# A change to a kernel

A Trainium2 kernel in Tile for eight cores. Each change is traced through the code before it is run; then its result is given, and at the end why.

## The inputs

From the reference program:

~~~python
kernel_name = 'mk_macaron_d1_jaxref_r8_fc11b5'
_drawn_inputs = setup_float32
def setup_float32(seed: int=0):
    np.random.seed(seed)
    _w = jnp.asarray
    def _L0_attn_setup():
        import math
        import jax, jax.numpy as jnp
        import numpy as np
        EMBED_DIM = 128
        NUM_HEADS = 16
        HEAD_DIM = EMBED_DIM // NUM_HEADS
        def _xavier(key, fan_in, fan_out):
            lim = math.sqrt(6.0 / (fan_in + fan_out))
            return jax.random.uniform(key, (fan_out, fan_in), jnp.float32, -lim, lim)
        key = jax.random.key(0)
        kx, kq, kk, kv, ko = jax.random.split(key, 5)
        B, L = (4, 256)
        x = jax.random.normal(kx, (B, L, EMBED_DIM), jnp.float32)
        return {'x': x, 'wq': _xavier(kq, EMBED_DIM, EMBED_DIM), 'bq': jnp.zeros((EMBED_DIM,), jnp.float32), 'wk': _xavier(kk, EMBED_DIM, EMBED_DIM), 'bk': jnp.zeros((EMBED_DIM,), jnp.float32), 'wv': _xavier(kv, EMBED_DIM, EMBED_DIM), 'bv': jnp.zeros((EMBED_DIM,), jnp.float32), 'wo': _xavier(ko, EMBED_DIM, EMBED_DIM), 'bo': jnp.zeros((EMBED_DIM,), jnp.float32)}
    _L0_attn_in = _L0_attn_setup()
    def _L0_ffn_setup():
        import jax, jax.numpy as jnp
        import numpy as np
        EMB = 128
        FF = 4 * EMB
        def _ternary(w):
            scale = jnp.maximum(jnp.mean(jnp.abs(w)), 1e-08)
            w_t = jnp.clip(jnp.round(w / scale), -1.0, 1.0)
            return w + jax.lax.stop_gradient(w_t - w)
        key = jax.random.key(0)
        kx, k1, k2, kb1, kb2 = jax.random.split(key, 5)
        x = jax.random.normal(kx, (4, 256, EMB), dtype=jnp.float32)
        lim1 = 1.0 / np.sqrt(EMB)
        lim2 = 1.0 / np.sqrt(FF)
        W1 = jax.random.uniform(k1, (FF, EMB), jnp.float32, -lim1, lim1)
        b1 = jax.random.uniform(kb1, (FF,), jnp.float32, -lim1, lim1)
        W2 = jax.random.uniform(k2, (EMB, FF), jnp.float32, -lim2, lim2)
        b2 = jax.random.uniform(kb2, (EMB,), jnp.float32, -lim2, lim2)
        return {'x': x, 'W1': W1, 'b1': b1, 'W2': W2, 'b2': b2}
    _L0_ffn_in = _L0_ffn_setup()
    _d = {'L0_attn_x': _L0_attn_in['x'], 'L0_attn_wq': _L0_attn_in['wq'], 'L0_attn_bq': _L0_attn_in['bq'], 'L0_attn_wk': _L0_attn_in['wk'], 'L0_attn_bk': _L0_attn_in['bk'], 'L0_attn_wv': _L0_attn_in['wv'], 'L0_attn_bv': _L0_attn_in['bv'], 'L0_attn_wo': _L0_attn_in['wo'], 'L0_attn_bo': _L0_attn_in['bo'], 'L0_ffn_W1': _L0_ffn_in['W1'], 'L0_ffn_b1': _L0_ffn_in['b1'], 'L0_ffn_W2': _L0_ffn_in['W2'], 'L0_ffn_b2': _L0_ffn_in['b2']}
    _x0 = _d['L0_attn_x']
    _d['L0_attn_x'] = jax.random.normal(jax.random.fold_in(jax.random.key(0), 1), (16, 512, 128), dtype=_x0.dtype)
    del _x0
    return _d
def setup_float32(seed=0):
    import zlib
    import numpy as np
    out = dict(_drawn_inputs(seed))
    spreads = {'L0_attn_bq': (0.0, 0.8),
     'L0_attn_bk': (0.0, 2.0),
     'L0_attn_bv': (0.0, 0.8),
     'L0_attn_bo': (0.0, 2.0)}
    factors = {'L0_attn_wq': 8.0,
     'L0_attn_wk': 8.0,
     'L0_attn_wv': 8.0,
     'L0_attn_wo': 8.0,
     'L0_ffn_b1': 8.0,
     'L0_ffn_b2': 64.0}
    for name, (base, spread) in spreads.items():
        noise = np.random.default_rng([zlib.crc32(name.encode()), seed]).standard_normal(out[name].shape)
        drawn = base * np.exp(spread * noise) if base else spread * noise
        out[name] = jnp.asarray(drawn.astype(out[name].dtype))
    for name, factor in factors.items():
        out[name] = (out[name] * factor).astype(out[name].dtype)
    return out
def setup_inputs():
    return {k: jnp.asarray(v).astype(jnp.bfloat16) for k, v in setup_float32(0).items()}
~~~

## The kernel

This version passes the check below.

~~~python
import concourse.bass as bass
import concourse.tile as tile
from concourse import mybir
from concourse.masks import make_identity
F32 = mybir.dt.float32
F16 = mybir.dt.float16
U32 = mybir.dt.uint32
I32 = mybir.dt.int32
U16 = mybir.dt.uint16
BF16 = mybir.dt.bfloat16
ALU = mybir.AluOpType
ACT = mybir.ActivationFunctionType
AX = mybir.AxisListType
MS = 64.0
SHIFT = 70.0
ZMAX = 1e33
def input_shard_spec():
    return {"L0_attn_x": (("core_a", "core_b", "hbm"), None, None)}
def kernel(tc, ins, outs):
    nc = tc.nc
    x, out = ins["L0_attn_x"], outs[0]
    NB = x.shape[0]
    E = mybir.EngineType
    with (
        tc.tile_pool(name="const", bufs=1) as cp,
        tc.tile_pool(name="work", bufs=2) as wp,
        tc.tile_pool(name="pp", bufs=7) as pp,
        tc.tile_pool(name="psS", bufs=2, space=bass.MemoryType.PSUM) as psS,
        tc.tile_pool(name="psM", bufs=3, space=bass.MemoryType.PSUM) as psM,
        tc.manual_schedule(engines={E.PE, E.Activation, E.DVE, E.Pool}),
    ):
        xin = [cp.tile([128, 4, 128], BF16, name=f"xin{b}") for b in range(NB)]
        xv = [x[b].rearrange("(p c) d -> p c d", c=4) for b in range(NB)]
        w1 = cp.tile([128, 4, 128], BF16, name="w1")
        w2 = cp.tile([128, 512], BF16, name="w2")
        wl = {n: cp.tile([128, 128], BF16, name=n) for n in ("wq", "wk", "wv", "wo")}
        b1b = cp.tile([128, 4], BF16, name="b1b")
        b2b = cp.tile([128, 128], BF16, name="b2b")
        bob = cp.tile([128, 128], BF16, name="bob")
        brow = cp.tile([1, 1, 128], BF16, name="brow")
        bvc = cp.tile([128, 1], BF16, name="bvc")
        nc.scalar.dma_start(out=w1[:], in_=ins["L0_ffn_W1"].rearrange("(p c) d -> p c d", c=4))
        nc.sync.dma_start(out=xin[0][:], in_=xv[0])
        nc.sync.dma_start(out=w2[:], in_=ins["L0_ffn_W2"][:, :])
        nc.scalar.preload_act_table_set("gelu_and_others")
        nc.scalar.dma_start(out=xin[1][:], in_=xv[1])
        nc.sync.dma_start(out=b1b[:], in_=ins["L0_ffn_b1"].rearrange("(p c) -> p c", c=4))
        nc.sync.dma_start(out=b2b[:], in_=ins["L0_ffn_b2"][:].partition_broadcast(128))
        for n in ("wk", "wq", "wv", "wo"):
            nc.sync.dma_start(out=wl[n][:], in_=ins["L0_attn_" + n][:, :])
        nc.sync.dma_start(out=brow[:, 0, :], in_=ins["L0_attn_bq"].rearrange("(o e) -> o e", o=1))
        nc.sync.dma_start(out=bvc[:], in_=ins["L0_attn_bv"].rearrange("(e o) -> e o", o=1))
        nc.sync.dma_start(out=bob[:], in_=ins["L0_attn_bo"][:].partition_broadcast(128))
        wz = cp.tile([128, 512], BF16, name="wz")
        nc.vector.memset(wz[:].bitcast(U32), 0)
        def warm(n, pool=psM):
            pw = pool.tile([128, 512], F32, tag="A" if pool is psM else "S", name="pw")
            for _ in range(n):
                nc.tensor.matmul(out=pw[:], lhsT=wz[:, 0:128], rhs=wz[:], start=True, stop=True)
        idb = cp.tile([128, 128], BF16, name="idb")
        make_identity(nc, idb[:])
        nhalf = cp.tile([128, 4], F32, name="nhalf")
        nc.gpsimd.memset(nhalf[:], -0.5)
        wqk = cp.tile([128, 2, 2, 8, 16], BF16, name="wqk")
        nc.vector.memset(wqk[:].rearrange("p a g j i -> p (a g j i)").bitcast(U32), 0)
        nmax = []
        for i in range(2):
            t = cp.tile([128, 2, 16, 16], BF16, name=f"nmax{i}")
            nc.vector.memset(t[:].rearrange("p a h i -> p (a h i)").bitcast(U32), 0)
            nmax.append(t)
        onesf = cp.tile([128, 128], F32, name="onesf")
        nc.vector.memset(onesf[:], 1.0 / 65536.0)
        c256 = cp.tile([128, 128], BF16, name="c256")
        nc.vector.memset(c256[:], 1.0 / 256.0)
        c128 = cp.tile([128, 128], BF16, name="c128")
        nc.vector.memset(c128[:], 1.0 / 128.0)
        browp = cp.tile([1, 3, 16, 16], F16, name="browp")
        nc.vector.memset(browp[:].rearrange("p a h i -> p (a h i)").bitcast(U32), 0)
        idh = cp.tile([128, 128], F16, name="idh")
        nc.gpsimd.tensor_copy(out=idh[:], in_=idb[:])
        vx = cp.tile([128, NB * 16, 4, 9], F16, name="vx")
        nc.gpsimd.memset(vx[:, :, :, 8:9], 1.0)
        kt = []
        for b in range(NB):
            t = cp.tile([128, 4, 16, 16], F16, name=f"kt{b}")
            nc.gpsimd.memset(t[:].rearrange("p c h i -> p (c h i)").bitcast(U32), 0)
            kt.append(t)
        negm = cp.tile([128, 1], F16, name="negm")
        nc.gpsimd.memset(negm[:], -1.0 / 512.0)
        def stats(st, xs, c):
            nc.vector.bn_stats(out=st[:, c, :], in_=xs[:, c, :])
        def rstd(mv, st, rs, c0, n):
            variance(mv, st, rs, c0, n)
            power(rs, c0, n)
        def variance(mv, st, rs, c0, n):
            for c in range(c0, c0 + n):
                nc.vector.bn_aggr(out=mv[:, c, :], in_=st[:, c, :])
            nc.vector.tensor_scalar(out=rs[:, c0 : c0 + n], in0=mv[:, c0 : c0 + n, 1], scalar1=1e-5, scalar2=None, op0=ALU.add)
        def power(rs, c0, n):
            nc.gpsimd.tensor_tensor(out=rs[:, c0 : c0 + n], in0=rs[:, c0 : c0 + n], in1=nhalf[:, :n], op=ALU.pow)
        def ln_tiles(n, tag):
            return [wp.tile([128, n, k] if k else [128, n], F32, tag=f"{tag}{nm}", name=nm) for nm, k in (("st", 6), ("mv", 2), ("rs", 0))]
        def ln_stats(xs, n, tag):
            st, mv, rs = ln_tiles(n, tag)
            for c0 in range(0, n, 2):
                stats(st, xs, c0)
                stats(st, xs, c0 + 1)
                rstd(mv, st, rs, c0, 2)
            return mv, rs
        def normalize(xs, n, tag, mv, rs, eng):
            xn = wp.tile([128, n, 128], F16, tag=tag + "xn", name="xn")
            for c in range(n):
                eng.tensor_scalar(out=xn[:, c, :], in0=xs[:, c, :], scalar1=mv[:, c, 0:1], scalar2=rs[:, c : c + 1],
                                  op0=ALU.subtract, op1=ALU.mult)
            return xn
        def turn(xn, n):
            ptt = psM.tile([128, n, 128], F16, tag="A", name="ptt")
            for c in range(n):
                nc.tensor.transpose(ptt[:, c, :], xn[:, c, :], idh[:])
            return ptt
        def ln_apply(xs, n, tag, mv, rs, xT=None):
            ptt = turn(normalize(xs, n, tag, mv, rs, nc.vector), n)
            if xT is None:
                xT = cp.tile([128, n, 128], F16, name=tag + "xT")
            nc.vector.tensor_copy(out=xT[:], in_=ptt[:])
            return xT
        def begin_hidden(n):
            return [begin_pair(n, c0) for c0 in (0, 2)]
        def begin_pair(n, c0):
            pair = psS.tile([128, 2, 512 if n > 2 else n * 128], F32, tag="S", name="ph")
            ph = pair[:, :, : n * 128]
            w = 1 if n > 2 else 2
            for c in range(0, 2, w):
                nc.tensor.matmul(out=ph[:, c : c + w, :], lhsT=b1T[:], rhs=idb[0:4, c0 + c : c0 + c + w].unsqueeze(2).to_broadcast([4, w, n * 128]),
                                 start=True, stop=False)
            return ph
        def hidden(xT, n, tag, phs=None):
            hs = wp.tile([128, 4, n, 128], F16, tag=tag + "h", name="hs")
            for c0 in (0, 2):
                yield hidden_pair(xT, n, hs, c0, phs[c0 // 2] if phs else begin_pair(n, c0))
        def hidden_pair(xT, n, hs, c0, ph=None):
            biased = ph is not None
            if not biased:
                pair = psS.tile([128, 2, 512 if n > 2 else n * 128], F32, tag="S", name="ph")
                ph = pair[:, :, : n * 128]
            for c in range(2):
                nc.tensor.matmul(out=ph[:, c, :], lhsT=w1T[:, c0 + c, :], rhs=xT.rearrange("p n t -> p (n t)"), start=not biased, stop=(not biased or c == 1 or n > 2))
            if biased:
                nc.scalar.activation(out=hs[:, c0 : c0 + 2].rearrange("p c n t -> p c (n t)"), in_=ph, func=ACT.Gelu)
            else:
                for c in range(2):
                    nc.scalar.activation(out=hs[:, c0 + c].rearrange("p n t -> p (n t)"), in_=ph[:, c, :], func=ACT.Gelu, bias=b1f[:, c0 + c : c0 + c + 1])
            return hs
        def hidden_b(xT, n, tag):
            hs = wp.tile([128, 4, n, 128], F16, tag=tag + "h", name="hs")
            for c0 in (0, 2):
                yield hidden_pair(xT, n, hs, c0)
        def all_of(gen):
            r = None
            for r in gen:
                pass
            return r
        def project_out(hs, n, py, resid):
            nc.tensor.matmul(out=py[:], lhsT=c256[:], rhs=b2b[:].unsqueeze(1).to_broadcast([128, n, 128]), start=True, stop=False)
            if resid is not None:
                nc.tensor.matmul(out=py[:], lhsT=idb[:], rhs=resid, start=False, stop=False)
            yield
            for c in range(4):
                for t in range(n):
                    nc.tensor.matmul(out=py[:, t, :], lhsT=hs[:, c, t, :], rhs=w2T[:, c, :], start=False, stop=(c == 3 and t == n - 1))
                yield
        wsum = cp.tile([128, 2], F32, name="wsum")
        thr = cp.tile([128, 2], F32, name="thr")
        nthr = cp.tile([128, 2], F32, name="nthr")
        def tern_sum(w, i, name):
            junk = cp.tile([128, 512], BF16, name=name + "j")
            nc.scalar.activation(out=junk[:], in_=w, func=ACT.Abs, accum_out=wsum[:, i : i + 1])
            pm = psM.tile([128, 512], F32, tag="A", name="pm")
            nc.tensor.matmul(out=pm[:, 0:1], lhsT=onesf[:], rhs=wsum[:, i : i + 1], start=True, stop=True)
            return pm
        def tern_cut(w, i, val, name, pm, between=None):
            nc.vector.tensor_scalar(out=thr[:, i : i + 1], in0=pm[:, 0:1], scalar1=1e-8, scalar2=0.5, op0=ALU.max, op1=ALU.mult)
            nc.vector.tensor_scalar(out=nthr[:, i : i + 1], in0=thr[:, i : i + 1], scalar1=-1.0, scalar2=None, op0=ALU.mult)
            pos = cp.tile([128, 512], BF16, name=name + "p")
            nc.vector.tensor_scalar(out=pos[:], in0=w, scalar1=thr[:, i : i + 1], scalar2=val, op0=ALU.is_gt, op1=ALU.mult)
            if between is not None:
                between()
            neg = cp.tile([128, 512], BF16, name=name + "n")
            nc.vector.tensor_scalar(out=neg[:], in0=w, scalar1=nthr[:, i : i + 1], scalar2=val, op0=ALU.is_lt, op1=ALU.mult)
            t = cp.tile([128, 512], BF16, name=name + "t")
            nc.vector.tensor_tensor(out=t[:], in0=pos[:], in1=neg[:], op=ALU.subtract)
            return t
        w1f = w1[:].rearrange("p c d -> p (c d)")
        warm(7)
        mv0, rs0 = ln_stats(xin[0], 4, "l10")
        pm1 = tern_sum(w1f, 0, "t1")
        warm(2)
        pm2 = tern_sum(w2[:], 1, "t2")
        warm(3)
        b1f = cp.tile([128, 4], F32, name="b1f")
        nc.gpsimd.tensor_copy(out=b1f[:], in_=b1b[:])
        xn0 = wp.tile([128, 4, 128], F16, tag="l10xn", name="xn")
        nmr = cp.tile([128, 4], F32, name="nmr")
        def apply0(c0):
            nc.vector.scalar_tensor_tensor(out=nmr[:, c0 : c0 + 2], in0=mv0[:, c0 : c0 + 2, 0], scalar=-1.0, in1=rs0[:, c0 : c0 + 2], op0=ALU.mult, op1=ALU.mult)
            for c in range(c0, c0 + 2):
                nc.scalar.activation(out=xn0[:, c, :], in_=xin[0][:, c, :], func=ACT.Identity, scale=rs0[:, c : c + 1], bias=nmr[:, c : c + 1])
        st1, mv1, rs1 = ln_tiles(4, "l11")
        stats(st1, xin[1], 0)
        stats(st1, xin[1], 1)
        apply0(0)
        stats(st1, xin[1], 2)
        stats(st1, xin[1], 3)
        t1 = tern_cut(w1f, 0, 1.0, "t1", pm1, lambda: apply0(2))
        w1T = cp.tile([128, 4, 128], F16, name="w1T")
        pt = psM.tile([128, 4, 128], BF16, tag="A", name="pt1")
        for c in range(4):
            nc.tensor.transpose(pt[:, c, :], t1[:, c * 128 : (c + 1) * 128], idb[:])
        nc.scalar.copy(out=w1T[:], in_=pt[:])
        ptt = turn(xn0, 4)
        xT1 = [cp.tile([128, 4, 128], F16, name=f"l1{b}xT") for b in range(NB)]
        nc.vector.tensor_copy(out=xT1[0][:], in_=ptt[:])
        rstd(mv1, st1, rs1, 0, 4)
        ids = cp.tile([128, 128], BF16, name="ids")
        nc.gpsimd.tensor_scalar(out=ids[:], in0=idb[:], scalar1=1.0 / MS, scalar2=0.0, op0=ALU.mult, op1=ALU.add)
        one1 = cp.tile([1, 1], F16, name="one1")
        nc.gpsimd.memset(one1[:], 1.0)
        nc.gpsimd.memset(browp[:, 1, :, 8:9], MS)
        nc.gpsimd.memset(browp[:, 2, :, 8:9], -SHIFT / MS)
        nc.gpsimd.tensor_scalar(out=browp[:, 0, :, 0:8], in0=brow[:, 0, :].rearrange("p (h i) -> p h i", h=16),
                                scalar1=0.25, scalar2=0.0, op0=ALU.mult, op1=ALU.add)
        bvb = cp.tile([128, 128], BF16, name="bvb")
        nc.gpsimd.tensor_copy(out=bvb[:], in_=bvc[:].to_broadcast([128, 128]))
        hs0 = all_of(hidden_b(xT1[0][:], 4, "f"))
        t2 = tern_cut(w2[:], 1, 0.5, "t2", pm2)
        p3 = psM.tile([128, 4, 128], BF16, tag="A", name="pt3")
        for i, n in enumerate(("wq", "wk", "wv", "wo")):
            nc.tensor.transpose(p3[:, i, :], wl[n][:], idb[:])
        py0 = psM.tile([128, 4, 128], F32, tag="po", bufs=1, name="py0")
        out0 = project_out(hs0, 4, py0, xin[0][:])
        next(out0)
        w2T = cp.tile([128, 4, 128], F16, name="w2T")
        pt = psM.tile([128, 4, 128], BF16, tag="A", name="pt2")
        t2v = t2[:].rearrange("d (p c) -> d c p", c=4)
        for c in range(4):
            nc.tensor.transpose(pt[:, c, :], t2v[:, c, :], idb[:])
        xn1 = wp.tile([128, 4, 128], F16, tag="l11xn", name="xn")
        def apply1(c0):
            for c in range(c0, c0 + 2):
                nc.vector.tensor_scalar(out=xn1[:, c, :], in0=xin[1][:, c, :], scalar1=mv1[:, c, 0:1], scalar2=rs1[:, c : c + 1], op0=ALU.subtract, op1=ALU.mult)
        apply1(0)
        nc.vector.tensor_copy(out=w2T[:], in_=pt[:])
        apply1(2)
        next(out0)
        next(out0)
        ptt = turn(xn1, 4)
        nc.vector.tensor_copy(out=xT1[1][:], in_=ptt[:])
        next(out0)
        next(out0)
        hs1 = all_of(hidden_b(xT1[1][:], 4, "f"))
        pb = psM.tile([128, 512], F32, tag="A", name="pb")
        for i in range(3):
            for g in range(2):
                nc.tensor.matmul(out=pb[:, i * 2 + g : i * 2 + g + 1], lhsT=browp[:, i, g * 8 : g * 8 + 8, :].rearrange("p j i -> p (j i)"),
                                 rhs=one1[:], start=True, stop=True)
        ptb = psM.tile([4, 128], BF16, tag="A", name="ptb")
        nc.tensor.transpose(ptb[:], b1b[:], idb[:])
        b1T = cp.tile([4, 128], BF16, name="b1T")
        mv, rs = ln_stats(py0, 4, "l20")
        for i in range(2):
            nc.vector.tensor_scalar(
                out=wqk[:, i, :, :, 0:8],
                in0=p3[:, i, :].rearrange("p (g j i) -> p g j i", g=2, j=8),
                scalar1=0.25 if i == 0 else 1.0, scalar2=None, op0=ALU.mult,
            )
        wkvo = cp.tile([128, 3, 128], BF16, name="wkvo")
        nc.vector.tensor_copy(out=wkvo[:], in_=p3[:, 1:4, :])
        bqk = cp.tile([128, 6], F32, name="bqk")
        nc.vector.tensor_copy(out=bqk[:], in_=pb[:, 0:6])
        mask = cp.tile([128, 8], F32, name="mask")
        nc.vector.tensor_reduce(out=mask[:], in_=idb[:].rearrange("p (j i) -> p j i", j=8), axis=AX.X, op=ALU.add)
        nc.vector.tensor_copy(out=b1T[:], in_=ptb[:])
        nc.scalar.preload_act_table_set("exp_and_others")
        xn = normalize(py0, 4, "l20", mv, rs, nc.vector)
        x1 = [cp.tile([128, 4, 128], F32, name=f"x1_{b}") for b in range(NB)]
        nc.scalar.copy(out=x1[0][:], in_=py0[:])
        py1 = psM.tile([128, 4, 128], F32, tag="A", name="py1")
        all_of(project_out(hs1, 4, py1, xin[1][:]))
        nc.scalar.copy(out=x1[1][:], in_=py1[:])
        kT = [cp.tile([128, 2, 512], F16, name=f"k{b}") for b in range(NB)]
        kBD = cp.tile([128, NB * 16, 512], F16, name="kBD")
        kS = cp.tile([128, NB * 16, 64], F16, name="kS")
        qA = cp.tile([128, NB * 2, 512], F16, name="qA")
        xTs = [cp.tile([128, 4, 128], F16, name=f"xT2{b}") for b in range(NB)]
        xTc = [cp.tile([128, 4, 128], F16, name=f"xTc{b}") for b in range(NB)]
        def center(b, xn, nxh=None):
            pm = psM.tile([128, 512], F32, tag="A", name="pmean")
            for c in range(4):
                nc.tensor.matmul(out=pm[:, 0:1], lhsT=xn[:, c, :], rhs=negm[:], start=(c == 0), stop=(c == 3))
            if nxh is not None:
                nc.vector.tensor_copy(out=nxh[:], in_=pm[:, 0:1])
            nxb = wp.tile([128, 1], F32, tag="nxb", name="nxb")
            nc.vector.tensor_copy(out=nxb[:], in_=pm[:, 0:1])
            return nxb
        def project(b, i, g, on_act):
            dst = (qA[:, 2 * b + g, :], kT[b][:, g, :])[i]
            src = (xTs, xTc)[i][b]
            pq = psM.tile([128, 512], F32, tag="A", name="pq")
            nc.tensor.matmul(out=pq[:], lhsT=wqk[:, i, g].rearrange("p j i -> p (j i)"),
                             rhs=src[:].rearrange("p n t -> p (n t)"), start=True, stop=True)
            bias = bqk[:, i * 2 + g : i * 2 + g + 1]
            if on_act:
                nc.scalar.activation(out=dst, in_=pq[:], func=ACT.Identity, bias=bias)
            else:
                nc.vector.tensor_scalar(out=dst, in0=pq[:], scalar1=bias, scalar2=None, op0=ALU.add)
        def spread(b, h, eng):
            eng.tensor_scalar(out=kBD[:, 16 * b + h, :], in0=kT[b][:, h // 8, :], scalar1=mask[:, h % 8 : h % 8 + 1], scalar2=0.0, op0=ALU.mult, op1=ALU.add)
        def begin_rows(nxh):
            pk = psM.tile([128, 4, 128], F32, tag="A", name="pk")
            nc.tensor.matmul(out=pk[:], lhsT=nxh[:].to_broadcast([128, 128]), rhs=wkvo[:, 0, :].unsqueeze(1).to_broadcast([128, 4, 128]),
                             start=True, stop=False)
            return pk
        def key_rows(b, pk=None):
            src = xTs[b] if pk is not None else xTc[b]
            first = pk is None
            if first:
                pk = psM.tile([128, 4, 128], F32, tag="A", name="pk")
            for c in range(4):
                nc.tensor.matmul(out=pk[:, c, :], lhsT=src[:, c, :], rhs=wkvo[:, 0, :], start=first, stop=first or c == 3)
            return pk[:].rearrange("p c (h i) -> p c h i", h=16)
        def key_squares(b, sq, src, gs, on_act):
            hs_ = slice(8 * gs[0], 8 * gs[-1] + 8)
            if on_act:
                nc.scalar.activation(out=sq[:, :, hs_, :], in_=src[:, :, hs_, :], func=ACT.Square)
                nc.scalar.copy(out=kt[b][:, :, hs_, 0:8], in_=src[:, :, hs_, :])
            else:
                nc.vector.tensor_copy(out=kt[b][:, :, hs_, 0:8], in_=src[:, :, hs_, :])
                nc.gpsimd.tensor_tensor(out=sq[:, :, hs_, :], in0=kt[b][:, :, hs_, 0:8], in1=kt[b][:, :, hs_, 0:8], op=ALU.mult)
        def select(b, sq, gs):
            nh = 8 * len(gs)
            k = kt[b][:, :, 8 * gs[0] : 8 * gs[0] + nh, :]
            n = wp.tile([128, 4, nh], F32, tag=f"n{nh}", name="n")
            nc.vector.tensor_reduce(out=n[:], in_=sq[:, :, 8 * gs[0] : 8 * gs[0] + nh, :], axis=AX.X, op=ALU.add)
            yield
            m = wp.tile([128, 2, nh], U16, tag=f"m{nh}", name="m")
            nc.vector.tensor_tensor(out=m[:], in0=n[:, 2:4], in1=n[:, 0:2], op=ALU.is_gt)
            n2 = wp.tile([128, 2, nh], F32, tag=f"n2{nh}", name="n2")
            nc.vector.tensor_tensor(out=n2[:], in0=n[:, 2:4], in1=n[:, 0:2], op=ALU.max)
            nc.vector.copy_predicated(out=k[:, 0:2, :, 0:8], mask=m[:].unsqueeze(3).to_broadcast([128, 2, nh, 8]), data=k[:, 2:4, :, 0:8])
            yield
            m2 = wp.tile([128, nh], U16, tag=f"m2{nh}", name="m2")
            nc.vector.tensor_tensor(out=m2[:], in0=n2[:, 1], in1=n2[:, 0], op=ALU.is_gt)
            nc.vector.copy_predicated(out=k[:, 0, :, 0:8], mask=m2[:].unsqueeze(2).to_broadcast([128, nh, 8]), data=k[:, 1, :, 0:8])
            yield
            ptt = psM.tile([128, len(gs), 128], F16, tag="A", name="pks")
            for i in range(len(gs)):
                nc.tensor.transpose(ptt[:, i, :], k[:, 0, 8 * i : 8 * i + 8, :].rearrange("p j i -> p (j i)"), idh[:])
            nc.vector.tensor_copy(out=ks[b][:, gs[0] : gs[0] + len(gs), :], in_=ptt[:].rearrange("p g (k o) -> p g k o", o=2)[:, :, :, 0])
            yield
        ks = [cp.tile([128, 2, 64], F16, name=f"ks{b}") for b in range(NB)]
        ready = set()
        def spread_s(b, h, eng):
            ready.add((b, h))
            eng.tensor_scalar(out=kS[:, 16 * b + h, :], in0=ks[b][:, h // 8, :], scalar1=mask[:, h % 8 : h % 8 + 1], scalar2=0.0, op0=ALU.mult, op1=ALU.add)
        def values(b, on_act):
            pv = psM.tile([128, 4, 128], F32, tag="A", name="pv")
            for c in range(4):
                nc.tensor.matmul(out=pv[:, c, :], lhsT=xTs[b][:, c, :], rhs=wkvo[:, 1, :], start=True, stop=True)
            for c in range(4):
                src = pv[:, c].rearrange("p (h i) -> p h i", h=16)
                dst = vx[:, 16 * b : 16 * b + 16, c, 0:8]
                if on_act:
                    nc.scalar.copy(out=dst, in_=src)
                else:
                    nc.vector.tensor_copy(out=dst, in_=src)
        units = [(0, 0, 2), (0, 2, 2), (1, 0, 2), (1, 2, 1), (1, 3, 1)]
        LAST = units[-1]
        items = [(u, tuple(range(h, h + 2 // u[2]))) for u in units for h in range(0, 16, 2 // u[2])]
        qBt, pos_, Ps = {}, {}, {}
        x2 = {u: cp.tile([128, u[2], 128], F32, name=f"x2{i}") for i, u in enumerate(units)}
        xT3t = [cp.tile([128, 4, 128], F16, name=f"xT3{b}") for b in range(NB)]
        xT3 = {(b, c0, n): xT3t[b][:, c0 : c0 + n, :] for b, c0, n in units}
        zmax = cp.tile([128, len(units)], F32, name="zmax")
        def search(u, h, w):
            b, c0, n = u
            nm = nmax[units.index(u) % 2]
            for qc in range(n):
                c = c0 + qc
                pa = psM.tile([128, w, 64], F32, tag="A", name="pa")
                nc.tensor.matmul(out=pa[:], lhsT=qA[:, 2 * b + h // 8, c * 128 : c * 128 + 128], rhs=kS[:, 16 * b + h : 16 * b + h + w, :], start=True, stop=True)
                nc.vector.tensor_reduce(out=nm[:, qc, h : h + w, 8], in_=pa[:], axis=AX.X, op=ALU.max, negate=True)
        def shifted(u, g, heads):
            b, c0, n = u
            nm = nmax[units.index(u) % 2]
            pq = psM.tile([128, n * 128], F32, tag="A", name="pqB")
            for qc in range(n):
                nc.tensor.matmul(out=pq[:, qc * 128 : qc * 128 + 128], lhsT=nm[:, qc, 8 * g : 8 * g + 8, :].rearrange("p j i -> p (j i)"),
                                 rhs=ids[:], start=True, stop=True)
            t = wp.tile([128, n * 128], F16, tag="qB", bufs=4, name="qB")
            nc.vector.scalar_tensor_tensor(out=t[:], in0=pq[:], scalar=bqk[:, 4 + g : 5 + g], in1=qA[:, 2 * b + g, c0 * 128 : (c0 + n) * 128],
                                           op0=ALU.add, op1=ALU.add)
            for h in heads:
                qBt[u, h] = t
        def scores(u, hs_):
            b, c0, n = u
            s = psS.tile([128, len(hs_), 4, n * 128], F32, tag="S", name="s")
            for i, h in enumerate(hs_):
                for kc in range(4):
                    nc.tensor.matmul(out=s[:, i, kc, :], lhsT=kBD[:, 16 * b + h, kc * 128 : kc * 128 + 128], rhs=qBt[u, h][:], start=True, stop=True)
            P = pp.tile([128, len(hs_), 4, n * 128], BF16, tag="P", name="P")
            nc.scalar.activation(out=P[:], in_=s[:], func=ACT.Exp)
            for i, h in enumerate(hs_):
                Ps[u, h] = P[:, i]
        def weigh(u, hs_):
            b, c0, n = u
            if hs_[0] == 0:
                pos_[u] = psM.tile([128, n, 16, 9], F32, tag="po", bufs=1, name="po")
            for h in hs_:
                for qc in range(n):
                    for kc in range(4):
                        nc.tensor.matmul(out=pos_[u][:, qc, h, :], lhsT=Ps[u, h][:, kc, qc * 128 : qc * 128 + 128],
                                         rhs=vx[:, 16 * b + h, kc, :], start=(kc == 0), stop=(kc == 3))
        def finish(u, po, check, lnt=None):
            b, c0, n = u
            i = units.index(u)
            rz = wp.tile([128, n, 16], F32, tag="rz" if lnt is None else "rzl", name="rz")
            nc.vector.reciprocal(out=rz[:], in_=po[:, :, :, 8])
            on = wp.tile([128, n, 16, 8], F16, tag="on" if lnt is None else "onl", name="on")
            nc.vector.tensor_tensor(out=on[:], in0=po[:, :, :, 0:8], in1=rz[:].unsqueeze(3).to_broadcast([128, n, 16, 8]), op=ALU.mult)
            if check:
                nc.vector.tensor_reduce(out=zmax[:, i : i + 1], in_=po[:, :, :, 8], axis=AX.XY, op=ALU.max)
            yield
            if i < 2:
                yield
            ptt = psM.tile([128, n, 128], F16, tag="A", name="pot")
            for qc in range(n):
                nc.tensor.transpose(ptt[:, qc, :], on[:, qc].rearrange("p h i -> p (h i)"), idh[:])
            oT = wp.tile([128, n, 128], F16, tag="oT" if lnt is None else "oTl", name="oT")
            nc.vector.tensor_copy(out=oT[:], in_=ptt[:])
            yield
            pz = psM.tile([128, n, 128], F32, tag="A", name="pz")
            for qc in range(n):
                nc.tensor.matmul(out=pz[:, qc, :], lhsT=oT[:, qc, :], rhs=wkvo[:, 2, :], start=True, stop=True)
            nc.vector.tensor_tensor(out=x2[u][:], in0=pz[:], in1=x1[b][:, c0 : c0 + n, :], op=ALU.add)
            if lnt is None:
                yield
            st, mv, rs = lnt or ln_tiles(n, "l3")
            for c in range(n):
                stats(st, x2[u], c)
            rstd(mv, st, rs, 0, n)
            yield
            if lnt is None:
                if i < 2:
                    yield
                    yield
                yield
                yield from apply3(u, mv, rs)
        def apply3(u, mv, rs):
            xn = normalize(x2[u], u[2], "l3", mv, rs, nc.vector)
            yield
            if units.index(u) < 3:
                yield
            ptt = turn(xn, u[2])
            nc.vector.tensor_copy(out=xT3[u], in_=ptt[:])
        def prepare(b, xn):
            ptt = turn(xn, 4)
            nc.vector.tensor_copy(out=xTs[b][:], in_=ptt[:])
            yield
            nxb = center(b, xn)
            yield
            nc.vector.tensor_scalar(out=xTc[b][:], in0=xTs[b][:], scalar1=nxb[:, 0:1], scalar2=None, op0=ALU.add)
            yield
            sq = wp.tile([128, 4, 16, 8], F32, tag="sq", name="sq")
            key_squares(b, sq, key_rows(b), (0, 1), False)
            yield
            project(b, 1, 0, False)
            yield
            later = list(range(16))
            def key():
                if later:
                    spread(b, later.pop(0), nc.gpsimd)
            t = select(b, sq, (0, 1))
            next(t)
            key()
            yield
            project(b, 1, 1, True)
            key()
            yield
            next(t)
            next(t)
            key()
            yield
            key()
            yield
            next(t)
            key()
            yield
            project(b, 0, 0, False)
            for h in range(4):
                spread_s(b, h, nc.gpsimd)
            yield
            for h in range(4, 8):
                spread_s(b, h, nc.gpsimd)
            key()
            yield
            key()
            yield
            project(b, 0, 1, False)
            key()
            yield
            small = list(range(8, 16))
            while small or later:
                for h in small[:2]:
                    spread_s(b, h, nc.gpsimd)
                del small[:2]
                key()
                yield
                if len(later) == 5:
                    values(b, False)
        nm2 = cp.tile([128, 4, 8, 16], BF16, name="nm2")
        nc.gpsimd.memset(nm2[:].rearrange("p c h i -> p (c h i)").bitcast(U32), 0)
        def redo(us, lnt):
            pall = cp.tile([128, NB * 16, 4, 9], F32, name="pall")
            qs = cp.tile([128, 512], F16, name="qs")
            qc_ = cp.tile([128, 512], F16, name="qc_")
            kc_ = cp.tile([128, 512], F16, name="kc_")
            vc = cp.tile([128, 4, 9], F16, name="vc")
            mx = cp.tile([128, 4], BF16, name="mx")
            Pr = cp.tile([128, 4, 512], BF16, name="Pr")
            bs = sorted({u[0] for u in us})
            with tc.For_i(2 * bs[0], 2 * bs[-1] + 2, 1) as bg:
                nc.vector.tensor_copy(out=qc_[:], in_=qA[:, bass.ds(bg, 1), :].rearrange("p o k -> p (o k)"))
                with tc.For_i(0, 8, 1) as j:
                    nc.vector.tensor_copy(out=kc_[:], in_=kBD[:, bass.ds(bg * 8 + j, 1), :].rearrange("p o k -> p (o k)"))
                    for qc in range(4):
                        pa = psM.tile([128, 512], F32, tag="A", name="ra")
                        nc.tensor.matmul(out=pa[:], lhsT=qc_[:, qc * 128 : qc * 128 + 128], rhs=kc_[:], start=True, stop=True)
                        nc.vector.tensor_reduce(out=mx[:, qc : qc + 1], in_=pa[:], axis=AX.X, op=ALU.max, negate=True)
                    nc.vector.tensor_copy(out=nm2[:, :, bass.ds(j, 1), 8], in_=mx[:].unsqueeze(2))
                pq = psM.tile([128, 512], F32, tag="A", name="rqB")
                for qc in range(4):
                    nc.tensor.matmul(out=pq[:, qc * 128 : qc * 128 + 128], lhsT=nm2[:, qc].rearrange("p j i -> p (j i)"),
                                     rhs=ids[:], start=True, stop=True)
                nc.vector.tensor_tensor(out=qs[:], in0=pq[:], in1=qc_[:], op=ALU.add)
                with tc.For_i(0, 8, 1) as j:
                    nc.vector.tensor_copy(out=kc_[:], in_=kBD[:, bass.ds(bg * 8 + j, 1), :].rearrange("p o k -> p (o k)"))
                    nc.vector.tensor_copy(out=vc[:], in_=vx[:, bass.ds(bg * 8 + j, 1), :, :].rearrange("p o c i -> p (o c) i"))
                    for half in range(2):
                        s = psS.tile([128, 2, 512], F32, tag="S", name="rs")
                        for i in range(2):
                            kc = half * 2 + i
                            nc.tensor.matmul(out=s[:, i, :], lhsT=kc_[:, kc * 128 : kc * 128 + 128], rhs=qs[:], start=True, stop=True)
                        nc.scalar.activation(out=Pr[:, half * 2 : half * 2 + 2, :], in_=s[:], func=ACT.Exp)
                    po = psM.tile([128, 4, 9], F32, tag="A", name="rpo")
                    for qc in range(4):
                        for kc in range(4):
                            nc.tensor.matmul(out=po[:, qc, :], lhsT=Pr[:, kc, qc * 128 : qc * 128 + 128], rhs=vc[:, kc, :],
                                             start=(kc == 0), stop=(kc == 3))
                    nc.vector.tensor_copy(out=pall[:, bass.ds(bg * 8 + j, 1), :, :].rearrange("p o c i -> p (o c) i"), in_=po[:])
            for b, c0, n in us:
                all_of(finish((b, c0, n), pall[:, 16 * b : 16 * b + 16, c0 : c0 + n, :].rearrange("p h c i -> p c h i"), False, lnt))
        def flagged(i, n):
            big = wp.tile([128, n], F32, tag=f"big{i}", name="big")
            nc.vector.tensor_scalar(out=big[:], in0=zmax[:, i : i + n], scalar1=ZMAX, scalar2=None, op0=ALU.is_gt)
            yield
            pf = psM.tile([128, 512], F32, tag="A", name="pf")
            nc.tensor.matmul(out=pf[0:1, 0:n], lhsT=one_col[:], rhs=big[:], start=True, stop=True)
            flag = wp.tile([1, 1], I32, tag=f"flag{i}", name="flag")
            nc.vector.tensor_reduce(out=flag[:], in_=pf[0:1, 0:n], axis=AX.X, op=ALU.max)
            flags[i] = flag
            yield
        flags = {}
        def guard(flag, us, table, lnt=None):
            v = nc.values_load(flag[0:1, 0:1], skip_runtime_bounds_check_because="only compared with zero")
            with tc.If(v > 0, preferred_fallthrough_block=False):
                redo(us, lnt)
                nc.scalar.preload_act_table_set(table)
        one_col = cp.tile([128, 1], F32, name="one_col")
        nc.gpsimd.memset(one_col[:], 1.0)
        ptt = turn(xn, 4)
        nxh = cp.tile([128, 1], F16, name="nxh")
        nxb = center(0, xn, nxh)
        pk = begin_rows(nxh)
        warm(1, psS)
        nc.vector.tensor_copy(out=xTs[0][:], in_=ptt[:])
        nc.vector.tensor_scalar(out=xTc[0][:], in0=xTs[0][:], scalar1=nxb[:, 0:1], scalar2=None, op0=ALU.add)
        st, mv, rs = ln_tiles(4, "l21")
        for c in range(4):
            stats(st, x1[1], c)
        sq0 = wp.tile([128, 4, 16, 8], F32, tag="sq", name="sq")
        src = key_rows(0, pk)
        key_squares(0, sq0, src, (0,), True)
        project(0, 0, 0, True)
        project(0, 1, 0, True)
        key_squares(0, sq0, src, (1,), True)
        values(0, True)
        warm(1, psS)
        sel = select(0, sq0, (0,))
        next(sel)
        next(sel)
        next(sel)
        variance(mv, st, rs, 0, 4)
        next(sel)
        project(0, 1, 1, True)
        spread_s(0, 0, nc.vector)
        spread_s(0, 1, nc.vector)
        spread_s(0, 2, nc.gpsimd)
        spread_s(0, 3, nc.gpsimd)
        power(rs, 0, 4)
        plan = []
        for u, hs_ in [(u, range(g * 8, g * 8 + 8)) for u in units[1:] for g in range(2)]:
            w = 4
            for h in hs_[::w]:
                plan.append((search, (u, h, w), w * u[2] // 2))
            plan.append((shifted, (u, hs_[0] // 8, hs_), 0))
        nxt = 16
        def ahead():
            nonlocal nxt
            fn, args, n = plan.pop(0)
            fn(*args)
            nxt += n
        def target(k):
            return k + 11
        search(units[0], 0, 2)
        warm(2, psS)
        spread(0, 0, nc.vector)
        shifted(units[0], 0, (0, 1))
        project(0, 0, 1, True)
        for h in range(4, 8):
            spread_s(0, h, nc.gpsimd)
        spread(0, 1, nc.vector)
        for h in range(2, 8):
            spread(0, h, nc.gpsimd)
        xn = wp.tile([128, 4, 128], F16, tag="l21xn", name="xn")
        def apply2(c0):
            for c in range(c0, c0 + 2):
                nc.gpsimd.tensor_scalar(out=xn[:, c, :], in0=x1[1][:, c, :], scalar1=mv[:, c, 0:1], scalar2=rs[:, c : c + 1], op0=ALU.subtract, op1=ALU.mult)
        apply2(0)
        sel = select(0, sq0, (1,))
        def steps(n):
            for _ in range(n):
                next(sel)
        wob = cp.tile([128, 128], F32, name="wob")
        def constant():
            pz = psM.tile([128, 128], F32, tag="A", name="pz")
            nc.tensor.matmul(out=pz[:], lhsT=c128[:], rhs=bob[:], start=True, stop=False)
            nc.tensor.matmul(out=pz[:], lhsT=bvb[:], rhs=wkvo[:, 2, :], start=False, stop=True)
            nc.vector.tensor_copy(out=wob[:], in_=pz[:])
        start = {
            13: [constant],
            0: [lambda: search(units[0], 2, 2), lambda: steps(1)],
            1: [lambda: shifted(units[0], 0, (2, 3)), lambda: search(units[0], 4, 4)],
            2: [lambda: shifted(units[0], 0, range(4, 8)), lambda: steps(2)],
            4: [lambda: steps(1)],
            6: [lambda: search(units[0], 8, 4)],
            7: [lambda: shifted(units[0], 1, range(8, 12)), lambda: search(units[0], 12, 4)],
            10: [lambda: shifted(units[0], 1, range(12, 16))],
        }
        background = [prepare(1, xn)]
        ov = out.rearrange("(r b) (p c) d -> b p r c d", b=NB, c=4)
        def mine(b, c0, n, py, us):
            m = cp.tile([128, n, 128], BF16, name=f"mine{b}{c0}")
            for u in us:
                part = slice(u[1] - c0, u[1] - c0 + u[2])
                nc.vector.tensor_tensor(out=m[:, part, :], in0=py[:, part, :], in1=x2[u][:], op=ALU.add)
            return b, c0, n, m
        def send(b, c0, n, m):
            every = cp.tile([128, 8, n * 128], BF16, name=f"every{b}{c0}")
            with tc.collective(replica_groups=[list(range(8))], shared_outs=[every[:]], sems=1) as cc:
                (recv,) = cc.sems
                cc.remote_dma_broadcast_einops(every[:], m[:].rearrange("p n d -> p (n d)"), remote_sem=recv, repeat="R p f -> S p R f")
                cc.wait_inc(recv, 16, acquire=[every[:]])
            nc.sync.dma_start(out=ov[b][:, :, c0 : c0 + n, :], in_=every[:].rearrange("p r (c d) -> p r c d", c=n))
        def second(t):
            f = flagged(0, 2)
            yield
            next(f)
            next(t)
            yield
            next(f)
            for _ in t:
                yield
            warm(2)
            guard(flags[0], units[:2], "exp_and_others")
            nc.scalar.preload_act_table_set("gelu_and_others")
            py = psM.tile([128, 4, 128], F32, tag="A", name="py")
            h = hidden(xT3t[0][:], 4, "f")
            o = project_out(next(h), 4, py, None)
            next(h)
            nc.scalar.preload_act_table_set("exp_and_others")
            for _ in range(3):
                next(o)
            yield
            next(o)
            next(o)
            m = mine(0, 0, 4, py, units[:2])
            yield
            yield
            send(*m)
        def third(t):
            f = flagged(2, 2)
            next(f)
            next(t)
            yield
            next(f)
            for _ in t:
                yield
        waiting = []
        hold = 0
        for k, (u, h) in enumerate(items):
            scores(u, h)
            waiting.append((u, h))
            for f in start.get(k, ()):
                f()
            if k == 14:
                for b in range(NB):
                    nc.gpsimd.tensor_tensor(out=x1[b][:], in0=x1[b][:], in1=wob[:].unsqueeze(1).to_broadcast([128, 4, 128]), op=ALU.add)
            if k == 4:
                for h in range(8, 16):
                    spread_s(0, h, nc.vector if h < 12 else nc.gpsimd)
                apply2(2)
                for h in range(10, 16):
                    spread(0, h, nc.gpsimd)
            if k in (5, 6):
                spread(0, k + 3, nc.vector)
            if k > 7 and plan and nxt <= target(k):
                fn, (u2, h2, w2), n2 = plan[0]
                if fn is shifted or (u2[0], h2 + w2 - 1) in ready:
                    ahead()
            for t in background[:2] if k > 7 else ():
                try:
                    next(t)
                except StopIteration:
                    background.remove(t)
            if hold:
                hold -= 1
                continue
            for _ in range(1 + (k % 2 == 0 or k > 56)):
                if len(waiting) > 2:
                    pu, ph = waiting.pop(0)
                    weigh(pu, ph)
                    if ph[-1] == 15:
                        t = finish(pu, pos_[pu], True)
                        next(t)
                        background.insert(0, second(t) if pu == units[1] else third(t) if pu == units[3] else t)
                        hold = 2
                        break
        for t in background:
            all_of(t)
        nc.scalar.preload_act_table_set("gelu_and_others")
        guard(flags[2], units[2:4], "gelu_and_others")
        warm(1)
        weigh(*waiting[0])
        weigh(*waiting[1])
        lnt = ln_tiles(1, "l4")
        t = finish(LAST, pos_[LAST], True, lnt)
        next(t)
        hs = wp.tile([128, 4, 3, 128], F16, tag="f2h", name="hs")
        hidden_pair(xT3t[1][:, 0:3, :], 3, hs, 0)
        ph = begin_pair(3, 2)
        next(t)
        hidden_pair(xT3t[1][:, 0:3, :], 3, hs, 2, ph)
        f = flagged(4, 1)
        next(f)
        next(t)
        next(f)
        py = psM.tile([128, 3, 128], F32, tag="po", bufs=1, name="py")
        o = project_out(hs, 3, py, None)
        for _ in range(3):
            next(o)
        warm(1)
        all_of(o)
        warm(1)
        guard(flags[4], [LAST], "gelu_and_others", lnt)
        phs = begin_hidden(1)
        every = cp.tile([128, 8, 2, 128], BF16, name="every12")
        every0 = cp.tile([128, 8, 256], BF16, name="every10")
        with tc.collective(replica_groups=[list(range(8))], shared_outs=[every0[:], every[:]], sems=3) as cc:
            last = apply3(LAST, *lnt[1:])
            next(last)
            m = mine(1, 0, 2, py[:, 0:2, :], units[2:3])[3]
            cc.remote_dma_broadcast_einops(every0[:], m[:].rearrange("p n d -> p (n d)"), remote_sem=cc.sems[0], repeat="R p f -> S p R f")
            all_of(last)
            m = mine(1, 2, 1, py[:, 2:3, :], units[3:4])[3]
            cc.remote_dma_broadcast_einops(every[:, :, 0, :], m[:, 0, :], remote_sem=cc.sems[1], repeat="R p f -> S p R f")
            hs = all_of(hidden(xT3[LAST], 1, "f3", phs))
            py = psM.tile([128, 1, 128], F32, tag="A", name="py")
            all_of(project_out(hs, 1, py, None))
            m = mine(1, 3, 1, py, [LAST])[3]
            cc.remote_dma_broadcast_einops(every[:, :, 1, :], m[:, 0, :], remote_sem=cc.sems[2], repeat="R p f -> S p R f")
            cc.wait_inc(cc.sems[0], 16, acquire=[every0[:]])
            nc.sync.dma_start(out=ov[1][:, :, 0:2, :], in_=every0[:].rearrange("p r (c d) -> p r c d", c=2))
            cc.wait_inc(cc.sems[1], 16, acquire=[every[:, :, 0, :]])
            cc.wait_inc(cc.sems[2], 16, acquire=[every[:, :, 1, :]])
        nc.sync.dma_start(out=ov[1][:, :, 2:4, :], in_=every[:])
~~~

## The check

Each version is built for the chip and then run in the instruction-level simulator with its race detector on. The run must end, and the outputs must be finite and agree with the reference within bounds. A version can fail by a data race, a semaphore race, a deadlock, NaN or inf, wrong values, a read of memory that it has not written, or a refusal by the build. The simulator fills memory that was never written with NaN and refuses most reads of bytes that still belong to an earlier tile. Tile gives a tile its slot at its first write; tiles of one tag take their slots in the order in which the code first writes them, while other ready work may be reordered; a deadlock over slots is found when the kernel is built. The race detector takes semaphore waits and drains, with what follows from them, as order. Queue order serves between TensorE's matmuls and transposes, except in the row-tile case below; on another engine it does not order a compute instruction's write after an earlier compute instruction's read, whatever the distance. It also counts as data races, when nothing orders them, two engines on one PSUM bank and 32-partition quadrant, reads included; two matmuls from different row tiles of one tiling mode into one bank and quadrant; and two Pool instructions in which different Q7 cores both read or both write the same 16 partitions, the cores being counted from each operand's start partition. A wait on an engine's compute instruction covers its earlier compute instructions. Most reads of SBUF or PSUM bytes last written under another tensor's name are refused, padding included.

## Change 1, to the kernel above

~~~diff
--- before.py
+++ after.py
@@ -24,7 +24,7 @@
     with (
         tc.tile_pool(name="const", bufs=1) as cp,
         tc.tile_pool(name="work", bufs=2) as wp,
-        tc.tile_pool(name="pp", bufs=7) as pp,
+        tc.tile_pool(name="pp", bufs=14) as pp,
         tc.tile_pool(name="psS", bufs=2, space=bass.MemoryType.PSUM) as psS,
         tc.tile_pool(name="psM", bufs=3, space=bass.MemoryType.PSUM) as psM,
         tc.manual_schedule(engines={E.PE, E.Activation, E.DVE, E.Pool}),
@@ -705,6 +705,8 @@
             next(f)
             for _ in t:
                 yield
+        def lag(k):
+            return 2 + min(max(k - 8, 0) // 3, 8) if k < 34 else max(2, 10 - (k - 34) * 2 // 3)
         waiting = []
         hold = 0
         for k, (u, h) in enumerate(items):
@@ -735,8 +737,8 @@
             if hold:
                 hold -= 1
                 continue
-            for _ in range(1 + (k % 2 == 0 or k > 56)):
-                if len(waiting) > 2:
+            for _ in range(1 + (k % 2 == 0 or k > 40)):
+                if len(waiting) > lag(k):
                     pu, ph = waiting.pop(0)
                     weigh(pu, ph)
                     if ph[-1] == 15:
@@ -747,6 +749,8 @@
                         break
         for t in background:
             all_of(t)
+        while len(waiting) > 2:
+            weigh(*waiting.pop(0))
         nc.scalar.preload_act_table_set("gelu_and_others")
         guard(flags[2], units[2:4], "gelu_and_others")
         warm(1)
~~~

### Trace

1. The hunks, in diff order.
   - Pool `pp` goes from 7 to 14 slots. This touches tag "P", in SBUF.
   - A new Python function `lag(k)` allocates nothing.
   - The weigh loop may take two items for `k > 40` instead of `k > 56`, and compares `len(waiting)` with `lag(k)`. This moves the `weigh` and `finish` calls (tag "po", reads of `P`) and the `second`/`third` generators.
   - A drain `while len(waiting) > 2` runs after the loop.

2. Space. `P` is `[128, len(hs_), 4, n * 128]` BF16. With n=2 and one head that is 1·4·256·2 = 2048 B, and with n=1 and two heads it is also 2048 B. Seven more slots cost 14,336 B, so the pool is 28,672 B. For the rest, `const` comes to about 125,500 B: kBD 32,768, the `every` tiles 16,384, the redo tiles about 11,900 once by tag, the ternary tiles 8,192, and smaller ones. `work` is about 38,000 B. The total is near 192,000 B against about 208 KiB (212,992 B) usable, by the Trainium skill's SBUF page. The margin is about 20 KB, so it fits.

3. Can a new `P` need a slot whose reader comes later in the code? `scores` runs before `weigh`, so the length after each append must stay at or below 14. There are 48 + 16 = 64 items.
   - k=2..10: 3→2. k=11 (lag 3): stays 3. k=14: 4. k=17: 5. k=20: 6, with items 0..14 weighed.
   - k=21: 7→6 weighs item 15, so unit 0 finishes and `hold` = 2. k=22: 7. k=23: 8. k=24 (lag 7): 9→7.
   - k=29: 9. k=32: 10. k=33..35: 11→10. k=36: 11→9. k=37: 10→9. k=38: 10→8.
   - k=39: 9→8 weighs item 31, so unit 1 finishes. k=40: 9. k=41: 10. k=42: 11→9.
   - k=45: 8→6. k=48: 5→3. k=49: 4→2 weighs 46 and 47, so unit 2 finishes.
   - k=52: 5→3. k=53: 4→2. k=57 weighs item 55, so unit 3 finishes. k=60: 5→3. k=61..63 end at 2.
   The peak is 11, below 14. No slot cycle forms on "P".

4. Tail. It uses `weigh(*waiting[0])` and `weigh(*waiting[1])`. Two entries remain, 62 and 63, so the added `while` does nothing. `LAST` began at item 56, which was weighed at k=60, so `pos_[LAST]` exists.

5. Tag "po" has one slot. Does a unit's first `weigh` come before the previous unit's reads? `next(t)` right after the last weigh emits `rz`, `on` and `zmax`, and then the loop breaks. The next unit's weigh is at least three trips later, so its wait is on instructions already issued.

6. Generators. `prepare` has about 22 yields from k=8 and ends near k=31, with only unit 0's `finish` beside it, so `background[:2]` starves neither. Unit 0's `finish` runs k=22..32, before `second` begins at k=40. `second` reaches `guard(flags[0], units[:2], ...)` at k=50, forms `m` at k=51 and sends at k=53. Unit 3's generator enters at k=57, when `second` is gone. The `xT3t[0]` halves are therefore both written before `hidden` reads them.

7. New overlap: unit 2's `finish` starts at k=49 and sits ahead of `second`. At k=50 it writes `oT` (tag "oT", two slots), whose reader `pz` comes at k=51, and then the guard's `redo` traces two more `oT` tiles. Does that exhaust the tag? Unit 2 holds one slot. The first redo `oT` takes the other and is read by its own `pz` inside `all_of`, which frees it for the second. With slots taken from a free pool, one suffices. A strictly rotating choice would point at unit 2's slot, but the pool is described as free slots. `on` and `rz` of unit 2 have already been read, and its `l3` tiles do not exist yet.

8. PSUM tag "A" across k=50→51: `py` holds one of three slots. `search` and unit 2's `pz` are each consumed where they are made, leaving two slots to turn over. Each `weigh` accumulation closes over kc=0..3 before the next starts, so the has_written rule in the Trainium skill's PSUM page is respected whatever the lag.

9. Inputs of the delayed weighs: `vx` is written by `values` before either version reads it, and nothing rewrites `kBD`, `qA` or `x1` between the old and new times. `x1 += wob` at k=14 still precedes unit 0's finish at k=21. The searches and `qB` depend on `plan`, which the lag does not touch.

10. Weighing. The counts close, the values are the same, and Tile orders the moved reads. The riskiest new access is the redo's `oT` while unit 2's is live, closed by `nc.tensor.matmul(out=pz[:, qc, :], lhsT=oT[:, qc, :], ...)` freeing the other slot. The forecast is a pass.

Verdict before the run: it passes the check (chance of passing: 83 in 100).

### Result

The version deadlocked.

~~~text
concourse.bass_interp.DeadlockException: Deadlock detected!
Tile oT_1750 (needed by I-1650, BassTileConditionalBlock from kernel.py::575) is waiting for a slot of tag 'oT' (without tag= or offset=, a tile's tag is its name) of pool 'work' (bufs=2); only 1 of that tag's slots is held (by oT_1634), but this control-flow block can't start until as many are free as its body uses.
If the tiles on a line above must be live at the same time, raise bufs= for their tag or give some of them another tag.
Core 0, ins I-1802, InstLoadActFuncSet from kernel.py::685 deadlocked waiting for instruction I-1650, BassTileConditionalBlock from kernel.py::575 to start in instruction I-1802
Core 0, ins I-1806, InstMatmult from kernel.py::134 deadlocked waiting for instruction I-1650, BassTileConditionalBlock from kernel.py::575 to start in instruction I-1806
Core 0, ins I-1806, InstMatmult from kernel.py::134 deadlocked waiting for instruction I-1722, InstMatmult from kernel.py::552 to start in instruction I-1806
Core 0, ins I-1807, InstMatmult from kernel.py::134 deadlocked waiting for instruction I-1722, InstMatmult from kernel.py::552 to start in instruction I-1807
Core 0, ins I-1807, InstMatmult from kernel.py::134 deadlocked waiting for instruction I-1806, InstMatmult from kernel.py::134 to start in instruction I-1807
Core 0, ins I-1808, InstMatmult from kernel.py::147 deadlocked waiting for instruction I-1800, InstTensorCopy from kernel.py::464 to complete in instruction I-1808
Core 0, ins I-1808, InstMatmult from kernel.py::147 deadlocked waiting for instruction I-1771, InstTensorCopy from kernel.py::464 to complete in instruction I-1808
Core 0, ins I-1808, InstMatmult from kernel.py::147 deadlocked waiting for instruction I-1806, InstMatmult from kernel.py::134 to start in instruction I-1808
Core 0, ins I-1808, InstMatmult from kernel.py::147 deadlocked waiting for instruction I-1722, InstMatmult from kernel.py::552 to start in instruction I-1808
[cut]
~~~

## Trying a fix

The message says that the conditional block I-1650 cannot start while `oT_1634` holds one of the two `oT` slots, because the block can't start until as many slots are free as its body uses. The body of `guard(flags[0], units[:2], ...)` traces two `finish` calls, hence two `oT` tiles. With `lag(k)` and `k > 40`, item 31 is weighed at k=39 and `second` reaches the guard at k=50. Item 47 is weighed at k=49, so unit 2's `finish` writes its `oT` at k=50 just before the guard, and its reader `pz` comes at k=51, behind the block. The repair here puts that last read before the guard. Joining unit 2's two steps does so without touching the lag, the slots or the other units. The message is cut after these lines.

~~~diff
--- before.py
+++ after.py
@@ -438,5 +438,6 @@
             oT = wp.tile([128, n, 128], F16, tag="oT" if lnt is None else "oTl", name="oT")
             nc.vector.tensor_copy(out=oT[:], in_=ptt[:])
-            yield
+            if i != 2:
+                yield
             pz = psM.tile([128, n, 128], F32, tag="A", name="pz")
             for qc in range(n):
~~~

At k=50 unit 2 now issues `oT`, `pz` and `x2` before `second` traces the guard, so both `oT` slots can be free. Its `rz` and `on` are read by then, and its `l3` tiles first appear at k=51. Tag "A" has no tile with a reader behind the guard. No space is added, and the later guards come after the background has drained. The remaining risk is a later fault that this deadlock hid. Chance of passing: 88 in 100.

The patched version passed the check.

The run confirms that joining unit 2's steps clears the deadlock with `lag(k)`, the 14 slots and `k > 40` kept; the patched version was not run on a chip. It cures the fault for the check and gives up only unit 2's one-trip gap between the `oT` copy and `pz`. Tag "oT" still has two slots, so another shift could bring the clash back; a separate tag for the redo tiles is another place to mend.

## Why change 1 failed

The deciding rule comes from the message: a control-flow block "can't start until as many are free as its body uses", counted at entry for the whole body. Timing alone protected these lines before the change. In the first kernel item 31 is weighed at k=33 and the guard falls at k=44, while unit 2's `oT` is written at k=50 there too, so no "oT" tile was live at the guard.

On a chip. The build stops while the instructions are being ordered, so no program exists and nothing reaches a chip.

The trace in hindsight. The forecast was wrong at step 7. It found the right tag, the right trip and the two redo tiles, then closed with "With slots taken from a free pool, one suffices." That assumed that the second redo tile could reuse the first one's slot while the body runs. A Tile `If` is scheduled as a discrete unit, and by the message it can't start until as many slots are free as its body uses, so the demand had to be met beforehand.

The printed code showed that demand: `for b, c0, n in us:` over `units[:2]` against `tc.tile_pool(name="work", bufs=2)`, with a `yield` between the `oT` copy and the `pz` matmul. Step 10 repeats the false closure. Step 6 is also off by one, without effect: unit 0's `finish` ends at k=31, not k=32.

The weigh counts of step 3, including the peak of 11, recount correctly, and so does the guard's trip in step 6. The patched version leaves them all as they are.

To carry over. When a change shifts interleaved generators around a Tile `If`, count for each tag the slots the whole body uses plus the tiles written before the block, and not used in its body, whose last reader is issued after it. That sum must fit in `bufs`.
